# A change to a kernel

A Trainium2 kernel in raw Bass. Each change is traced through the code before it is run; then its result is given, and at the end why.

## The inputs

From the reference program:

~~~python
kernel_name = 'mk_perceiver_d1_seqx_r2_c8b27d'
~~~

The reference program's inputs, by name, type and shape:

~~~text
x: float32 [1, 512, 512]
ctx_1024: float32 [1, 8192, 512]
fside_BxSxS2_0: float32 [1, 512, 8192]
L0_xattn_Wq: float32 [512, 512]
L0_xattn_bq: float32 [512]
L0_xattn_Wk: float32 [512, 512]
L0_xattn_bk: float32 [512]
L0_xattn_Wv: float32 [512, 512]
L0_xattn_bv: float32 [512]
L0_xattn_beta_risk: float32 []
L0_xattn_beta_prio: float32 []
L0_xattn_beta_impl: float32 []
L0_attn_W_qkv: float32 [1536, 512]
L0_attn_b_qkv: float32 [1536]
L0_ffn_gate_w: float32 [8, 512]
L0_ffn_experts_gate_up: float32 [8, 1408, 512]
L0_ffn_experts_down: float32 [8, 512, 704]
L0_ffn_shared_gate_w: float32 [1408, 512]
L0_ffn_shared_up_w: float32 [1408, 512]
L0_ffn_shared_down_w: float32 [512, 1408]
L0_ffn_shared_expert_gate_w: float32 [1, 512]
~~~

## The kernel

This version passes the check below. Parts that the changes do not touch are left out, as marked.

~~~python
from contextlib import ExitStack
import concourse.bass as bass
from concourse import mybir
F32 = mybir.dt.float32
F32R = mybir.dt.float32r
ALU = mybir.AluOpType
ACT = mybir.ActivationFunctionType
AX_X = mybir.AxisListType.X
P = 128
D = 512
S = 512
T = 8192
KC = D // P
ST = S // P
CT = T // P
U = 4
E = 8
NI = 704
GROUPS = E // 2 + 1
GT = 2 * NI // P
MIX = NI // P
WB = 3 * (E // 2) + 1
EPS = 1e-5
# ... lines 24 to 32 stand in the diff
        KB = 1024
        base = 16512
        def at(name, shape, dt, kb):
            return nc.alloc_sbuf_tensor_at(name, shape, dt, offset=base + int(kb * KB))
        def sem(name):
            return scope.enter_context(nc.semaphore(name))
        x = at("x", [P, ST, D], F32, 0)
        ident = at("ident", [P, P], F32, 8)
        ones = at("ones", [P, P], F32, 8.5)
# ... lines 42 to 44 left out
        cols = at("cols", [P, 20], F32, 10)
        stats = at("stats", [P, ST, 6], F32, 10.125)
        mv = at("mv", [P, ST, 2], F32, 10.25)
        std = at("std", [P, ST], F32, 10.3125)
        rstd = at("rstd", [P, ST], F32, 10.34375)
# ... lines 50 to 53 left out
        rinv = at("rinv", [P, ST], F32, 10.5)
        betas = at("betas", [P, 3], F32, 10.53125)
        lg = at("lg", [P, ST, E + 1], F32, 10.5625)
        ex = at("ex", [P, ST, E + 1], F32, 10.75)
        wn = at("wn", [P, ST, E + 1], F32, 11)
        rank = at("rank", [P, ST, E], F32, 11.25)
        qk_hi = at("qk_hi", [P, KC, S], F32R, 12)
        qk_lo = at("qk_lo", [P, KC, S], F32R, 20)
# ... lines 62 to 90 stand in the diff
        qT = at("qT", [P, KC, S], F32, 12)
        kT = at("kT", [P, KC, S], F32, 20)
        v = at("v", [P, ST, D], F32, 32)
        probs = at("probs", [P, ST, S], F32, 40)
        pT = at("pT", [P, ST, S], F32, 48)
# ... lines 96 to 132 stand in the diff
        wT_psum, wT_ready, wb_psum, wb_even, wb_odd = sem("wT_psum"), sem("wT_ready"), sem("wb_psum"), sem("wb_even"), sem("wb_odd")
        whi_ready, wlo_ready, g_psum, u_psum = sem("whi_ready"), sem("wlo_ready"), sem("g_psum"), sem("u_psum")
# ... lines 135 to 141 stand in the diff
        @block.sync
        def _(sp):
            sp.dma_start(x[:, :, :], x_in.rearrange("(t p) d -> p t d", p=P)).then_inc(x_loaded, 16)
            sp.dma_start(wq[:, :, :], wq_in).then_inc(wqk_loaded, 16)
            sp.dma_start(wk[:, :, :], wk_in).then_inc(wqk_loaded, 16)
            for s in range(U):
                sp.dma_start(ring1[:, s, :, :], stream1[s]).then_inc(ring1_full[s], 16)
            with sp.Fori(1, CT // U) as g:
# ... lines 150 to 166 stand in the diff
                    sp.wait_ge(wlo_ready, g * GT + (j - GT + 1))
                    sp.dma_start(raw[:, j, :, :], ffn_in[g * GT + j]).then_inc(raw_full[j], 16)
            for st in range(ST):
                sp.wait_ge(y_ready, st + 1)
                sp.dma_start(out[st * P:(st + 1) * P, :], x[:, st, :]).then_inc(out_stored, 16)
            sp.wait_ge(out_stored, 16 * ST)
        @block.gpsimd
        def _(pool):
            steps = [0]
            def step(ins):
                steps[0] += 1
                ins.then_inc(pool_step, 1)
                pool.wait_ge(pool_step, steps[0])
# ... lines 180 to 183 left out
            step(pool.memset(causal[:, :], 0.0))
            step(pool.affine_select(out=causal[:, :], in_=causal[:, :], compare_op=ALU.is_ge, fill=NEG,
                                    base=0, pattern=[[-1, P]], channel_multiplier=1))
            step(pool.memset(lower[:, :], 1.0))
            low = lower[:, :].rearrange("p (e j) -> p e j", j=E)
            pool.affine_select(out=low, in_=low, compare_op=ALU.is_gt, fill=0.0,
                               base=0, pattern=[[1, E], [-1, E]], channel_multiplier=0).then_inc(consts_ready, 1)
            with pool.Fori(0, CT // U) as g:
                for s in range(U):
# ... lines 193 to 202 stand in the diff
                    pool.wait_ge(whi_ready, g * GT + (j + 1))
                    pool.tensor_tensor(w_lo[:, j % HL, :, :], raw[:, j, :, :], w_hi[:, j % HL, :, :].bitcast(F32),
                                       ALU.subtract).then_inc(wlo_ready, 1)
        @block.scalar
        def _(act):
            act.dma_start(cols[:, 0:16], cols_in).then_inc(small_loaded, 16)
# ... lines 209 to 259 stand in the diff
                act.activation(w_hi[:, j % HL, :, :], raw[:, j, :, :], ACT.Copy).then_inc(whi_ready, 1)
            def silu(g, j):
                act.wait_ge(g_psum, g * GT + (j + 1))
                act.wait_ge(prod_done, g * GT + (j - pair_reuse(j) + 1 + CREDIT))
# ... lines 264 to 278 stand in the diff
            for m in range(0, WB, 2):
                act.wait_ge(wb_psum, m + 1)
                act.activation(wb[:, m, :], ps[:, WB_BANKS[m % 3], :], ACT.Copy).then_inc(wb_even, 1)
            with act.Fori(0, GROUPS - 1) as g:
                group(g, False)
            group(GROUPS - 1, True)
        @block.tensor
        def _(pe):
# ... lines 287 to 300 stand in the diff
                return mm
            def open_sums():
                for b in range(4, 8):
# ... lines 304 to 320 stand in the diff
                    pe.wait_ge(hi1_ready, g * U + (s + 1))
                    pe.wait_ge(att_ready, g * U + (s + 1))
                    for k in range(KC):
                        hi = c_hi[:, s % 2, k * P:(k + 1) * P]
                        pe.matmul(ps[:, s, :], hi, qk_hi[:, k, :], start=(k == 0), stop=False)
                        pe.matmul(ps[:, s, :], hi, qk_lo[:, k, :], start=False, stop=False)
                    pe.wait_ge(lo1_ready, g * U + (s + 1))
                    for k in range(KC):
                        mm = pe.matmul(ps[:, s, :], c_lo[:, s % 2, k * P:(k + 1) * P], qk_hi[:, k, :],
                                       start=False, stop=(k == KC - 1))
                    mm.then_inc(s_psum, 1)
            pe.wait_ge(max_done, CT + 1)
            for q in range(ST):
                mm = pe.transpose(ps[:, 0, q * P:(q + 1) * P], runmax[:, q * P:(q + 1) * P], ident[:, :])
            mm.then_inc(maxT_psum, 1)
            pe.wait_ge(diag_ready, 1)
            for q in range(ST):
# ... lines 338 to 389 stand in the diff
            mm.then_inc(logit_psum, 1)
            def up(g, j):
                n = g * GT
                pe.wait_ge(whi_ready, n + (j + 1))
                pe.wait_ge(wlo_ready, n + (j + 1))
                pe.wait_ge(prod_done, n + (j - pair_reuse(j) + 1 + CREDIT))
                for part, bank, done in ((0, j % 2, g_psum), (1, 2 + j % 2, u_psum)):
                    for k in range(KC):
                        hi, lo = (w[:, j % HL, part, k * P:(k + 1) * P] for w in (w_hi, w_lo))
                        pe.matmul(ps[:, bank, :], hi, l_hi[:, k, :], start=(k == 0), stop=False)
                        pe.matmul(ps[:, bank, :], hi, l_lo[:, k, :], start=False, stop=False)
                        mm = pe.matmul(ps[:, bank, :], lo, l_hi[:, k, :], start=False, stop=(k == KC - 1))
                    mm.then_inc(done, 1)
            def down(g, j):
                pe.wait_ge(h_ready, g * GT + (j + 1))
                for st in range(ST):
                    hi, lo = (h[:, j % 2, st * P:(st + 1) * P] for h in (h_hi, h_lo))
                    for a, b in ((hi, w_hi), (hi, w_lo), (lo, w_hi)):
                        mm = pe.matmul(ps[:, 4 + st, :], a, b[:, j % HL, 2, :], start=False, stop=False,
                                       skip_group_check=True)
                mm.then_inc(down_done, 1)
            pe.wait_ge(split3_ready, KC)
            up(0, 0)
            pe.wait_ge(wn_ready, 1)
            for st in range(ST):
                mm = pe.matmul(ps[0:E + 1, 5, st * P:(st + 1) * P], wn[:, st, :], ident[:, :], start=True, stop=True)
            mm.then_inc(wT_psum, 1)
            pe.wait_ge(wT_ready, 1)
# ... lines 418 to 425 stand in the diff
            def group(g, last):
                for j in range(GT):
                    if j + 1 < GT:
                        up(g, j + 1)
                    elif not last:
                        up(g + 1, 0)
                    down(g, j)
            with pe.Fori(0, GROUPS - 1) as g:
                group(g, False)
            group(GROUPS - 1, True)
        @block.vector
        def _(dve):
            steps = [0]
            def step(ins):
# ... lines 440 to 463 stand in the diff
                ins = dve.tensor_scalar(bkb[:, k, :], ones[:, :], cols[:, 4 + k:5 + k], None, ALU.mult)
            ins.then_inc(bkb_ready, 1)
            dve.wait_ge(ln_ready, ST)
            for st in range(ST):
                ins = dve.tensor_tensor(x[:, st, :], x[:, st, :], bv_b[:, :], ALU.add)
            step(ins)
            step(dve.tensor_tensor(beta[:, :], betas[:, 0:1], betas[:, 1:2], ALU.add))
# ... lines 471 to 484 stand in the diff
                    dve.scalar_tensor_tensor(out=att[:, g * U + s, :], in0=ring1[:, s, 1, :], scalar=beta[:, 0:1],
                                             in1=ps[:, s, :], op0=ALU.mult, op1=ALU.add).then_inc(att_ready, 1)
                    dve.wait_ge(att_ready, g * U + (s + 1 + SB))
                    dve.wait_ge(max_done, g * U + (s + 1))
                    dve.tensor_tensor(runmax[:, :], runmax[:, :], att[:, g * U + s, :], ALU.max).then_inc(max_done, 1)
            dve.wait_ge(maxT_psum, 1)
            step(dve.tensor_reduce(mcol[:, :], ps[:, 0, :].rearrange("p (q c) -> p q c", q=ST), AX_X, ALU.max))
            for q in range(ST):
                ins = dve.tensor_scalar(diag[:, q, :], ident[:, :], mcol[:, q:q + 1], None, ALU.mult)
            ins.then_inc(diag_ready, 1)
            dve.wait_ge(maxb_psum, 1)
# ... lines 496 to 542 stand in the diff
            le = lg[:, :, 0:E]
            step(dve.tensor_reduce(mcol[:, :], le, AX_X, ALU.max))
            step(dve.tensor_tensor(le, le, mcol[:, :].unsqueeze(2).to_broadcast([P, ST, E]), ALU.subtract))
            dve.sem_inc(logit_ready, 1)
            other = le.unsqueeze(2).to_broadcast([P, ST, E, E])
            own = le.unsqueeze(3).to_broadcast([P, ST, E, E])
            gt = cmp_gt[:, :, :].rearrange("p t (e j) -> p t e j", j=E)
            ge = cmp_ge[:, :, :].rearrange("p t (e j) -> p t e j", j=E)
# ... lines 551 to 562 left out
            dve.reciprocal(wn[:, :, E], ex[:, :, E])
            step(dve.tensor_tensor(wn[:, :, 0:E], wn[:, :, 0:E], rinv[:, :].unsqueeze(2).to_broadcast([P, ST, E]),
                                   ALU.mult))
            dve.sem_inc(wn_ready, 1)
            unit = ident[0:E + 1, 0:E + 1]
            pairs = sel[0:E + 1, 0:WB - 1, :].rearrange("p (g a) c -> p g a c", a=3)
            for par in range(2):
                col = unit[:, par:E:2].unsqueeze(2)
                dve.tensor_copy(pairs[:, :, 2 * par, :], col.to_broadcast([E + 1, E // 2, P]))
# ... lines 572 to 578 stand in the diff
            dve.wait_ge(wb_even, (WB + 1) // 2)
            dve.wait_ge(wb_odd, WB // 2)
            def hidden(g, j, weight):
                n = g * GT
                dve.wait_ge(silu_done, n + (j + 1))
                dve.wait_ge(u_psum, n + (j + 1))
                dve.wait_ge(down_done, n + (j - pair_reuse(j) + 1 + CREDIT))
                dve.tensor_tensor(hid32[:, j % 2, :], gated[:, j % 2, :], ps[:, 2 + j % 2, :],
                                  ALU.mult).then_inc(prod_done, 1)
                dve.wait_ge(prod_done, n + (j + 1 + CREDIT))
                dve.tensor_tensor(hid32[:, j % 2, :], hid32[:, j % 2, :], weight, ALU.mult).then_inc(hid_done, 1)
                dve.wait_ge(hid_done, n + (j + 1))
                dve.tensor_copy(h_hi[:, j % 2, :], hid32[:, j % 2, :]).then_inc(hhi_ready, 1)
                dve.wait_ge(hhi_ready, n + (j + 1))
                dve.tensor_tensor(h_lo[:, j % 2, :], hid32[:, j % 2, :], h_hi[:, j % 2, :].bitcast(F32),
                                  ALU.subtract).then_inc(h_ready, 1)
# ... lines 595 to 600 left out
            dve.wait_ge(down_done, GROUPS * GT + CREDIT)
            for st in range(ST):
                dve.tensor_tensor(x[:, st, :], x[:, st, :], ps[:, 4 + st, :], ALU.add).then_inc(y_ready, 1)
def kernel(x, ctx_1024, fside_BxSxS2_0, L0_xattn_Wq, L0_xattn_bq, L0_xattn_Wk, L0_xattn_bk, L0_xattn_Wv, L0_xattn_bv,
# ... lines 605 to 610 left out
    def rows(w):
        w = np.asarray(w)
        return w.reshape(w.shape[0] // P, P, w.shape[1]).transpose(1, 0, 2)
    def columns(b):
        return np.asarray(b).reshape(-1, P).T
    ctx = np.asarray(ctx_1024)[0].reshape(CT, P, KC, P)
# ... lines 617 to 619 left out
    gate_rows = np.concatenate([gu[:, :NI].reshape(-1, D), np.asarray(L0_ffn_shared_gate_w)])
    up_rows = np.concatenate([gu[:, NI:].reshape(-1, D), np.asarray(L0_ffn_shared_up_w)])
    down_rows = np.concatenate([np.asarray(L0_ffn_experts_down).transpose(0, 2, 1).reshape(-1, D),
                                np.asarray(L0_ffn_shared_down_w).T])
    tiles = GROUPS * GT
    def turned(w):
        return w.reshape(tiles, P, KC, P).transpose(0, 3, 2, 1).reshape(tiles, P, D)
    b_qkv = np.asarray(L0_attn_b_qkv)
# ... lines 628 to 635 stand in the diff
        "gate_in": rows(np.concatenate([np.asarray(L0_ffn_gate_w), np.asarray(L0_ffn_shared_expert_gate_w)]).T),
        "ffn_in": np.stack([turned(gate_rows), turned(up_rows), down_rows.reshape(tiles, P, D)], axis=2),
        "cols_in": np.concatenate([columns(L0_xattn_bq), columns(L0_xattn_bk), columns(b_qkv[:2 * D])], axis=1),
        "bv_in": np.asarray(L0_xattn_bv).reshape(1, D),
        "bqkv_in": b_qkv[2 * D:].reshape(1, D),
        "betas_in": np.stack([np.asarray(L0_xattn_beta_risk), np.asarray(L0_xattn_beta_prio),
                              np.asarray(L0_xattn_beta_impl)]).reshape(1, 3),
# ... lines 643 to 651 left out
~~~

## The check

Each version is built for the chip and then run in the instruction-level simulator with its race detector on. The run must end, and the outputs must be finite and agree with the reference within bounds. A version can fail by a data race, a semaphore race, a deadlock, NaN or inf, wrong values, a read of memory that it has not written, or a refusal by the build. The simulator fills memory that was never written with NaN and refuses most reads of bytes that still belong to an earlier tile.

## Change 1, to the kernel above

~~~diff
--- before.py
+++ after.py
@@ -24,9 +24,11 @@
 SCALE = float(D) ** -0.5
 NEG = -1.0e30
 WB_BANKS = (4, 6, 7)
-HL = 3
+HL = 4
+R2 = 4
+DOWN = tuple(reversed(range(ST)))
 SB = 4
-CREDIT = 3
+CREDIT = 4
 def perceiver_layer(nc, x_in, stream1, ctx_in, wq_in, wk_in, wv_in, wqkv_in, gate_in, ffn_in,
                     cols_in, bv_in, bqkv_in, betas_in, out):
     with ExitStack() as scope:
@@ -62,29 +64,32 @@
         runmax = at("runmax", [P, S], F32, 28)
         shift = at("shift", [P, S], F32, 30)
         ring1 = at("ring1", [P, U, 2, D], F32, 32)
-        ring2 = at("ring2", [P, U, D], F32, 48)
-        c_hi = at("c_hi", [P, 2, D], F32R, 56)
-        c_lo = at("c_lo", [P, 2, D], F32R, 60)
-        p32 = at("p32", [P, 2, S], F32, 64)
-        p_hi = at("p_hi", [P, 2, S], F32R, 68)
-        p_lo = at("p_lo", [P, 2, S], F32R, 72)
+        ring2 = at("ring2", [P, R2, 2, D], F32, 48)
+        c_hi = at("c_hi", [P, 2, D], F32R, 68)
+        c_lo = at("c_lo", [P, 2, D], F32R, 72)
+        d_hi = at("d_hi", [P, 2, 2, D], F32R, 12)
+        d_lo = at("d_lo", [P, 2, 2, D], F32R, 20)
+        p32 = at("p32", [P, 2, 2, S], F32, 32)
+        p_hi = at("p_hi", [P, 2, 2, S], F32R, 40)
+        p_lo = at("p_lo", [P, 2, 2, S], F32R, 64)
+        expsum = at("expsum", [P, 2, S], F32, 72)
         att = at("att", [P, CT, S], F32, 76)
-        expsum = at("expsum", [P, S], F32, 204)
         qb = at("qb", [P, S], F32, 204)
         zero16 = at("zero16", [P, P], mybir.dt.bfloat16, 206)
         wq = at("wq", [P, KC, D], F32, 116)
         wk = at("wk", [P, KC, D], F32, 124)
         ln_a = at("ln_a", [P, ST, D], F32, 132)
         lnT_a = at("lnT_a", [P, KC, S], F32, 140)
-        qT_a = at("qT_a", [P, KC, S], F32, 148)
+        wqk = at("wqk", [P, KC, D], F32, 148)
         qk32 = at("qk32", [P, KC, S], F32, 156)
         bkb = at("bkb", [P, KC, P], F32, 164)
+        ub = at("ub", [P, KC, P], F32, 166)
+        cbias = at("cbias", [P, 2 * KC + 1], F32, 168)
         shift_t = at("shift_t", [P, S], F32, 32)
         diag = at("diag", [P, ST, P], F32, 34)
         bv_b = at("bv_b", [P, D], F32, 170)
         wv = at("wv", [P, KC, D], F32, 76)
         wqkv = at("wqkv", [P, KC, 3 * D], F32, 84)
-        rsum_b = at("rsum_b", [P, S], F32, 28)
         ln = at("ln", [P, ST, D], F32, 174)
         lnT = at("lnT", [P, KC, S], F32, 182)
         cT = at("cT", [P, KC, S], F32, 190)
@@ -96,37 +101,39 @@
         bqkv_b = at("bqkv_b", [P, D], F32, 198)
         raw = at("raw", [P, GT, 3, D], F32, 108)
         w_hi = at("w_hi", [P, HL, 3, D], F32R, 12)
-        w_lo = at("w_lo", [P, HL, 3, D], F32R, 30)
-        gated = at("gated", [P, 2, S], F32, 48)
-        hid32 = at("hid32", [P, 2, S], F32, 52)
-        h_hi = at("h_hi", [P, 2, S], F32R, 56)
-        h_lo = at("h_lo", [P, 2, S], F32R, 60)
-        ln3T = at("ln3T", [P, KC, S], F32, 64)
+        w_lo = at("w_lo", [P, HL, 3, D], F32R, 36)
+        h_hi = at("h_hi", [P, 2, S], F32R, 60)
+        h_lo = at("h_lo", [P, 2, S], F32R, 64)
+        gated = at("gated", [P, 2, S], F32, 68)
+        hid32 = at("hid32", [P, 2, S], F32, 72)
+        ln3T = at("ln3T", [P, KC, S], F32, 60)
         l_hi = at("l_hi", [P, KC, S], F32R, 182)
         l_lo = at("l_lo", [P, KC, S], F32R, 190)
         wb = at("wb", [P, WB, S], F32, 76)
-        wT = at("wT", [P, S], F32, 102)
-        sel = at("sel", [P, WB, P], F32, 198)
+        wT_hi = at("wT_hi", [P, S], F32R, 102)
+        wT_lo = at("wT_lo", [P, S], F32R, 104)
+        sel = at("sel", [P, WB, P], F32R, 198)
         cmp_gt = at("cmp_gt", [P, ST, E * E], F32, 72)
         cmp_ge = at("cmp_ge", [P, ST, E * E], F32, 73)
         ps = scope.enter_context(nc.psum_tensor("ps", [P, 8, 512], F32))
         x_loaded, wqk_loaded, small_loaded = sem("x_loaded"), sem("wqk_loaded"), sem("small_loaded")
         wv_loaded, wqkv_loaded, bqkv_loaded, out_stored = sem("wv_loaded"), sem("wqkv_loaded"), sem("bqkv_loaded"), sem("out_stored")
         ring1_full = [sem(f"ring1_full{s}") for s in range(U)]
-        ring2_full = [sem(f"ring2_full{s}") for s in range(U)]
+        ring2_full = [sem(f"ring2_full{s}") for s in range(R2)]
         raw_full = [sem(f"raw_full{s}") for s in range(GT)]
         pool_step, dve_step = sem("pool_step"), sem("dve_step")
         consts_ready = sem("consts_ready")
         var_ready, std_ready, ln_ready = sem("var_ready"), sem("std_ready"), sem("ln_ready")
         lnT_psum, lnT_ready = sem("lnT_psum"), sem("lnT_ready")
-        q_psum, q_ready, qk_psum, qk_ready = sem("q_psum"), sem("q_ready"), sem("qk_psum"), sem("qk_ready")
-        bkb_ready, qb_psum = sem("bkb_ready"), sem("qb_psum")
+        wqk_psum, wqk_ready, qk_psum, qk_ready = sem("wqk_psum"), sem("wqk_ready"), sem("qk_psum"), sem("qk_ready")
+        bkb_ready, bias_psum, ub_ready, qb_psum = sem("bkb_ready"), sem("bias_psum"), sem("ub_ready"), sem("qb_psum")
         hi1_ready, lo1_ready, s_psum = sem("hi1_ready"), sem("lo1_ready"), sem("s_psum")
         att_ready, max_done = sem("att_ready"), sem("max_done")
         maxT_psum, diag_ready, maxb_psum, shift_ready = sem("maxT_psum"), sem("diag_ready"), sem("maxb_psum"), sem("shift_ready")
         shifted, exp_done, p_hi_ready, p_lo_ready, summed = sem("shifted"), sem("exp_done"), sem("p_hi_ready"), sem("p_lo_ready"), sem("summed")
         hi2_ready, lo2_ready, pv_done = sem("hi2_ready"), sem("lo2_ready"), sem("pv_done")
-        sum_psum, cT_ready, o_psum, x_ready = sem("sum_psum"), sem("cT_ready"), sem("o_psum"), sem("x_ready")
+        sum_psum, cT_even, cT_odd, o_psum = sem("sum_psum"), sem("cT_even"), sem("cT_odd"), sem("o_psum")
+        sum_read = sem("sum_read")
         qkv_psum, qk2_ready, v_ready = sem("qkv_psum"), sem("qk2_ready"), sem("v_ready")
         sc_psum, nbias_ready, probs_ready, pT_psum, pT_ready, y_psum = sem("sc_psum"), sem("nbias_ready"), sem("probs_ready"), sem("pT_psum"), sem("pT_ready"), sem("y_psum")
         split3_ready, logit_psum, logit_ready, gexp_ready, wn_ready = sem("split3_ready"), sem("logit_psum"), sem("logit_ready"), sem("gexp_ready"), sem("wn_ready")
@@ -135,7 +142,7 @@
         silu_done, prod_done, hid_done, hhi_ready, h_ready, down_done = sem("silu_done"), sem("prod_done"), sem("hid_done"), sem("hhi_ready"), sem("h_ready"), sem("down_done")
         y_ready = sem("y_ready")
         def split_reuse(j):
-            return 2 if j < 2 else 5 if j == 2 else HL
+            return 3 if j < 3 else 7 if j == 3 else HL
         def pair_reuse(j):
             return 1 if j == 0 else 3 if j == 1 else 2
         block = scope.enter_context(nc.Block())
@@ -150,17 +157,17 @@
                 for s in range(U):
                     sp.wait_ge(att_ready, g * U + (s - U + 1 + SB))
                     sp.dma_start(ring1[:, s, :, :], stream1[g * U + s]).then_inc(ring1_full[s], 16)
-            for s in range(U):
-                sp.dma_start(ring2[:, s, :], ctx_in[s]).then_inc(ring2_full[s], 16)
-            with sp.Fori(1, CT // U) as g:
-                for s in range(U):
-                    sp.wait_ge(lo2_ready, g * U + (s - U + 1))
-                    sp.dma_start(ring2[:, s, :], ctx_in[g * U + s]).then_inc(ring2_full[s], 16)
-            sp.wait_ge(exp_done, 16)
+            for s in range(R2):
+                sp.dma_start(ring2[:, s, :, :], ctx_in[s]).then_inc(ring2_full[s], 16)
+            with sp.Fori(1, CT // 2 // R2) as g:
+                for s in range(R2):
+                    sp.wait_ge(lo2_ready, g * R2 + (s - R2 + 1))
+                    sp.dma_start(ring2[:, s, :, :], ctx_in[g * R2 + s]).then_inc(ring2_full[s], 16)
+            sp.wait_ge(exp_done, 8)
             sp.dma_start(wv[:, :, :], wv_in).then_inc(wv_loaded, 16)
             sp.dma_start(wqkv[:, :, :], wqkv_in).then_inc(wqkv_loaded, 16)
             for j in range(GT):
-                sp.wait_ge(exp_done, 19 + 3 * j)
+                sp.wait_ge(exp_done, (19 + 3 * j + 1) // 2)
                 sp.dma_start(raw[:, j, :, :], ffn_in[j]).then_inc(raw_full[j], 16)
             with sp.Fori(1, GROUPS) as g:
                 for j in range(GT):
@@ -193,10 +200,10 @@
                     pool.wait_ge(hi1_ready, g * U + (s + 1))
                     pool.tensor_tensor(c_lo[:, s % 2, :], ring1[:, s, 0, :], c_hi[:, s % 2, :].bitcast(F32),
                                        ALU.subtract).then_inc(lo1_ready, 1)
-            pool.wait_ge(shift_ready, 1)
-            with pool.Fori(0, CT // U) as g:
-                rows = att[:, bass.ds(g * U, U), :]
-                pool.tensor_tensor(rows, rows, shift[:, :].unsqueeze(1).to_broadcast([P, U, S]),
+            pool.wait_ge(shifted, 1)
+            with pool.Fori(1, CT // 2) as m:
+                rows = att[:, bass.ds(m * 2, 2), :]
+                pool.tensor_tensor(rows, rows, shift[:, :].unsqueeze(1).to_broadcast([P, 2, S]),
                                    ALU.add).then_inc(shifted, 1)
             with pool.Fori(0, GROUPS) as g:
                 for j in range(GT):
@@ -209,51 +216,66 @@
             act.dma_start(betas[:, :], betas_in.to_broadcast([P, 3])).then_inc(small_loaded, 16)
             act.dma_start(gate[:, :, :], gate_in).then_inc(small_loaded, 16)
             act.dma_start(bv_b[:, :], bv_in.to_broadcast([P, D])).then_inc(small_loaded, 16)
-            def root(n):
-                act.wait_ge(var_ready, n)
-                act.activation(std[:, :], mv[:, :, 1], ACT.Sqrt).then_inc(std_ready, 1)
-            def evacuate_lnT(n, to, bank):
-                for k in range(KC):
-                    act.wait_ge(lnT_psum, (n - 1) * KC + k + 1)
-                    act.activation(to[:, k, :], ps[:, bank + k, :], ACT.Copy).then_inc(lnT_ready, 1)
-            root(1)
-            evacuate_lnT(1, lnT_a, 4)
-            act.wait_ge(small_loaded, 64)
-            for e in range(KC):
-                act.wait_ge(q_psum, e + 1)
-                act.activation(qT_a[:, e, :], ps[:, e, :], ACT.Identity, bias=cols[:, e:e + 1]).then_inc(q_ready, 1)
+            def root(n, i, st):
+                act.wait_ge(var_ready, (n - 1) * ST + i + 1)
+                act.activation(std[:, st:st + 1], mv[:, st, 1:2], ACT.Sqrt).then_inc(std_ready, 1)
+            def evacuate_lnT(n, i, st, to, bank):
+                cut = slice(st * P, (st + 1) * P)
+                act.wait_ge(lnT_psum, (n - 1) * ST + i + 1)
+                act.activation(to[:, :, cut], ps[:, bank:bank + KC, cut], ACT.Copy).then_inc(lnT_ready, 1)
+            for st in range(ST):
+                root(1, st, st)
+            for d in range(KC):
+                act.wait_ge(wqk_psum, d + 1)
+                act.activation(wqk[:, d, :], ps[:, d, :], ACT.Copy).then_inc(wqk_ready, 1)
+            for st in range(ST):
+                evacuate_lnT(1, st, st, lnT_a, 4)
             with act.Fori(0, CT // U) as g:
                 for s in range(U):
                     act.wait_ge(s_psum, g * U + (s + 1))
                     act.wait_ge(ring1_full[s], g * 16 + 16)
                     act.activation(c_hi[:, s % 2, :], ring1[:, s, 0, :], ACT.Copy).then_inc(hi1_ready, 1)
             act.wait_ge(s_psum, CT + 2)
-            with act.Fori(0, CT // U) as g:
-                for s in range(U):
-                    act.wait_ge(pv_done, g * U + (s + 1))
+            with act.Fori(0, CT // 2 // R2) as g:
+                for s in range(R2):
+                    m = g * R2 + s
+                    act.wait_ge(summed, g * R2 + (s + 1))
+                    act.wait_ge(shifted, g * R2 + (s + 1))
+                    act.activation(p32[:, s % 2, :, :], att[:, bass.ds(m * 2, 2), :], ACT.Exp).then_inc(exp_done, 1)
+                    act.wait_ge(pv_done, g * R2 + (s + 1))
                     act.wait_ge(ring2_full[s], g * 16 + 16)
-                    act.activation(c_hi[:, s % 2, :], ring2[:, s, :], ACT.Copy).then_inc(hi2_ready, 1)
-                    if s == 0:
-                        act.wait_ge(shifted, g + 1)
-                    act.wait_ge(summed, g * U + (s + 1))
-                    act.activation(p32[:, s % 2, :], att[:, g * U + s, :], ACT.Exp).then_inc(exp_done, 1)
-                    act.wait_ge(exp_done, g * U + (s + 1))
-                    act.activation(p_hi[:, s % 2, :], p32[:, s % 2, :], ACT.Copy).then_inc(p_hi_ready, 1)
-            act.wait_ge(sum_psum, 1)
+                    act.activation(d_hi[:, s % 2, :, :], ring2[:, s, :, :], ACT.Copy).then_inc(hi2_ready, 1)
+                    act.wait_ge(exp_done, g * R2 + (s + 1))
+                    act.activation(p_hi[:, s % 2, :, :], p32[:, s % 2, :, :], ACT.Copy).then_inc(p_hi_ready, 1)
+            act.wait_ge(pv_done, CT // 2 + 2)
             act.dma_start(bqkv_b[:, :], bqkv_in.to_broadcast([P, D])).then_inc(bqkv_loaded, 16)
-            root(2)
-            evacuate_lnT(2, lnT, 4)
+            for k in range(0, KC, 2):
+                act.activation(cT[:, k, :], ps[:, 4 + k, :], ACT.Copy).then_inc(cT_even, 1)
+            root(2, 0, 0)
+            root(2, 1, 1)
+            root(2, 2, 2)
+            evacuate_lnT(2, 0, 0, lnT, 4)
+            root(2, 3, 3)
+            for st in range(1, ST):
+                evacuate_lnT(2, st, st, lnT, 4)
             for j in range(2 * KC):
-                act.wait_ge(qkv_psum, j + 1)
+                act.wait_ge(qkv_psum, ST + j + 1)
                 to = (qT if j < KC else kT)[:, j % KC, :]
-                act.activation(to, ps[:, j, :], ACT.Identity, bias=cols[:, 8 + j:9 + j]).then_inc(qk2_ready, 1)
-            for i in range(ST):
+                act.activation(to, ps[:, (4 + j) % 8, :], ACT.Identity, bias=cols[:, 8 + j:9 + j]).then_inc(qk2_ready, 1)
+            def exponentials(n, i):
                 w = (i + 1) * P
-                act.wait_ge(nbias_ready, i + 1)
+                act.wait_ge(nbias_ready, n + 1)
                 act.activation(probs[:, i, 0:w], ps[:, 4 + i, 0:w], ACT.Exp, bias=nbias[:, i:i + 1], scale=SCALE,
                                accum_out=rowsum[:, i:i + 1]).then_inc(probs_ready, 1)
-                act.wait_ge(pT_psum, i + 1)
+            def evacuate_pT(n, i):
+                w = (i + 1) * P
+                act.wait_ge(pT_psum, n + 1)
                 act.activation(pT[:, i, 0:w], ps[:, i, 0:w], ACT.Copy).then_inc(pT_ready, 1)
+            for n, i in enumerate(DOWN):
+                exponentials(n, i)
+                if n >= 1:
+                    evacuate_pT(n - 1, DOWN[n - 1])
+            evacuate_pT(ST - 1, DOWN[ST - 1])
             def high_parts(g, j):
                 act.wait_ge(down_done, g * GT + (j - split_reuse(j) + 1 + CREDIT))
                 act.wait_ge(raw_full[j], g * 16 + 16)
@@ -264,15 +286,18 @@
                 act.activation(gated[:, j % 2, :], ps[:, j % 2, :], ACT.Silu).then_inc(silu_done, 1)
             def group(g, last):
                 for j in range(GT):
-                    if j + 1 < GT:
-                        high_parts(g, j + 1)
+                    if j + 2 < GT:
+                        high_parts(g, j + 2)
                     elif not last:
-                        high_parts(g + 1, 0)
+                        high_parts(g + 1, j + 2 - GT)
                     silu(g, j)
-            root(3)
+            for n, st in enumerate(DOWN):
+                root(3, n, st)
             act.wait_ge(y_psum, ST)
             high_parts(0, 0)
-            evacuate_lnT(3, ln3T, 0)
+            for n, st in enumerate(DOWN):
+                evacuate_lnT(3, n, st, ln3T, 0)
+            high_parts(0, 1)
             act.wait_ge(logit_ready, 1)
             act.activation(ex[:, :, 0:E], lg[:, :, 0:E], ACT.Exp).then_inc(gexp_ready, 1)
             act.activation(ex[:, :, E], lg[:, :, E], ACT.Exp, scale=-1.0).then_inc(gexp_ready, 1)
@@ -287,14 +312,12 @@
             pe.sem_inc(s_psum, 2)
             pe.sem_inc(pv_done, 2)
             pe.sem_inc(down_done, CREDIT)
-            def turn_ln(n, src, bank):
+            def turn_ln(n, i, st, src, bank):
+                pe.wait_ge(ln_ready, (n - 1) * ST + i + 1)
                 for k in range(KC):
-                    for st in range(ST):
-                        if k == 0:
-                            pe.wait_ge(ln_ready, (n - 1) * ST + st + 1)
-                        mm = pe.transpose(ps[:, bank + k, st * P:(st + 1) * P], src[:, st, k * P:(k + 1) * P],
-                                          ident[:, :])
-                    mm.then_inc(lnT_psum, 1)
+                    mm = pe.transpose(ps[:, bank + k, st * P:(st + 1) * P], src[:, st, k * P:(k + 1) * P],
+                                      ident[:, :])
+                mm.then_inc(lnT_psum, 1)
             def product(bank, width, lhs, rhs, terms):
                 for k in range(terms):
                     mm = pe.matmul(ps[:, bank, 0:width], lhs(k), rhs(k), start=(k == 0), stop=(k == terms - 1))
@@ -304,17 +327,30 @@
                     for q in range(4):
                         pe.matmul(ps[:, b, q * P:(q + 1) * P], zero16[:, :], zero16[:, :], start=(q == 0), stop=False,
                                   skip_group_check=True)
+            pe.wait_ge(wqk_loaded, 32)
+            for d in range(KC):
+                product(d, D, lambda k: wq[:, k, d * P:(d + 1) * P], lambda k: wk[:, k, :], KC).then_inc(wqk_psum, 1)
+            pe.wait_ge(small_loaded, 64)
+            pe.wait_ge(bkb_ready, 1)
+            pe.wait_ge(wqk_ready, 1)
+            for d in range(KC):
+                for c, w, b in ((d, wk, 0), (KC + d, wq, KC)):
+                    for k in range(KC):
+                        pe.matmul(ps[:, 0, c:c + 1], w[:, k, d * P:(d + 1) * P], cols[:, b + k:b + k + 1],
+                                  start=(k == 0), stop=(k == KC - 1))
+            for k in range(KC):
+                mm = pe.matmul(ps[:, 0, 2 * KC:2 * KC + 1], bkb[:, k, :], cols[:, k:k + 1],
+                               start=(k == 0), stop=(k == KC - 1))
+            mm.then_inc(bias_psum, 1)
             pe.wait_ge(consts_ready, 1)
-            turn_ln(1, ln_a, 4)
-            pe.wait_ge(lnT_ready, KC)
-            pe.wait_ge(wqk_loaded, 32)
-            for e in range(KC):
-                product(e, S, lambda k: wq[:, k, e * P:(e + 1) * P], lambda k: lnT_a[:, k, :], KC).then_inc(q_psum, 1)
-            pe.wait_ge(q_ready, KC)
+            for st in range(ST):
+                turn_ln(1, st, st, ln_a, 4)
+            pe.wait_ge(lnT_ready, ST)
+            pe.wait_ge(wqk_ready, KC)
             for d in range(KC):
-                product(4 + d, S, lambda k: wk[:, k, d * P:(d + 1) * P], lambda k: qT_a[:, k, :], KC).then_inc(qk_psum, 1)
-            pe.wait_ge(bkb_ready, 1)
-            product(3, S, lambda k: bkb[:, k, :], lambda k: qT_a[:, k, :], KC).then_inc(qb_psum, 1)
+                product(4 + d, S, lambda k: wqk[:, k, d * P:(d + 1) * P], lambda k: lnT_a[:, k, :], KC).then_inc(qk_psum, 1)
+            pe.wait_ge(ub_ready, 1)
+            product(3, S, lambda k: ub[:, k, :], lambda k: lnT_a[:, k, :], KC).then_inc(qb_psum, 1)
             pe.wait_ge(qk_ready, KC + 1)
             with pe.Fori(0, CT // U) as g:
                 for s in range(U):
@@ -338,52 +374,72 @@
                 mm = pe.matmul(ps[:, 1, q * P:(q + 1) * P], ones[:, :], diag[:, q, :], start=True, stop=True)
             mm.then_inc(maxb_psum, 1)
             open_sums()
-            with pe.Fori(0, CT // U) as g:
-                for s in range(U):
-                    pe.wait_ge(hi2_ready, g * U + (s + 1))
-                    pe.wait_ge(p_hi_ready, g * U + (s + 1))
-                    for d in range(KC):
-                        pe.matmul(ps[:, 4 + d, :], c_hi[:, s % 2, d * P:(d + 1) * P], p_hi[:, s % 2, :],
-                                  start=False, stop=False, skip_group_check=True)
-                    pe.wait_ge(lo2_ready, g * U + (s + 1))
-                    for d in range(KC):
-                        pe.matmul(ps[:, 4 + d, :], c_lo[:, s % 2, d * P:(d + 1) * P], p_hi[:, s % 2, :],
-                                  start=False, stop=False, skip_group_check=True)
-                    pe.wait_ge(p_lo_ready, g * U + (s + 1))
-                    for d in range(KC):
-                        mm = pe.matmul(ps[:, 4 + d, :], c_hi[:, s % 2, d * P:(d + 1) * P], p_lo[:, s % 2, :],
-                                       start=False, stop=False, skip_group_check=True)
-                    mm.then_inc(pv_done, 1)
-            pe.wait_ge(summed, CT + 2)
-            pe.matmul(ps[:, 0, :], ones[:, :], expsum[:, :], start=True, stop=True).then_inc(sum_psum, 1)
+            with pe.Fori(0, CT // 2 // R2) as g:
+                for s in range(R2):
+                    m = g * R2 + (s + 1)
+                    slot = s % 2
+                    def add(a, b):
+                        for t in range(2):
+                            for d in range(KC):
+                                mm = pe.matmul(ps[:, 4 + d, :], a[:, slot, t, d * P:(d + 1) * P], b[:, slot, t, :],
+                                               start=False, stop=False, skip_group_check=True)
+                        return mm
+                    pe.wait_ge(hi2_ready, m)
+                    pe.wait_ge(p_hi_ready, m)
+                    add(d_hi, p_hi)
+                    pe.wait_ge(lo2_ready, m)
+                    add(d_lo, p_hi)
+                    pe.wait_ge(p_lo_ready, m)
+                    add(d_hi, p_lo).then_inc(pv_done, 1)
+            pe.wait_ge(summed, CT // 2 + 2)
+            for st in range(ST):
+                for t in range(2):
+                    mm = pe.matmul(ps[:, 3, st:st + 1], expsum[:, t, st * P:(st + 1) * P], ones[:, 0:1],
+                                   start=(t == 0), stop=(t == 1))
+            mm.then_inc(sum_psum, 1)
             pe.wait_ge(wv_loaded, 16)
-            pe.wait_ge(cT_ready, KC)
-            for st in range(ST):
+            pe.wait_ge(cT_even, KC // 2)
+            pe.wait_ge(cT_odd, KC // 2)
+            for st in range(ST):
+                if st == ST - 1:
+                    pe.wait_ge(sum_read, 1)
                 product(st, D, lambda k: cT[:, k, st * P:(st + 1) * P], lambda k: wv[:, k, :], KC).then_inc(o_psum, 1)
-            turn_ln(2, ln, 4)
-            pe.wait_ge(lnT_ready, 2 * KC)
             pe.wait_ge(wqkv_loaded, 16)
-            for j in range(2 * KC):
-                product(j, S, lambda k: wqkv[:, k, j * P:(j + 1) * P], lambda k: lnT[:, k, :], KC).then_inc(qkv_psum, 1)
-            for st in range(ST):
-                pe.wait_ge(qk2_ready, st + 1)
+            def value(st):
+                pe.wait_ge(lnT_ready, ST + st + 1)
                 product(st, D, lambda k: lnT[:, k, st * P:(st + 1) * P], lambda k: wqkv[:, k, 2 * D:3 * D],
                         KC).then_inc(qkv_psum, 1)
+            for st in range(ST):
+                turn_ln(2, st, st, ln, 4)
+                if st >= 1:
+                    value(st - 1)
+            value(ST - 1)
+            for j in range(2 * KC):
+                if j >= KC:
+                    pe.wait_ge(v_ready, j - KC + 1)
+                product((4 + j) % 8, S, lambda k: wqkv[:, k, j * P:(j + 1) * P], lambda k: lnT[:, k, :],
+                        KC).then_inc(qkv_psum, 1)
             pe.wait_ge(qk2_ready, 2 * KC)
-            for i in range(ST):
+            for i in DOWN:
                 w = (i + 1) * P
                 product(4 + i, w, lambda k: qT[:, k, i * P:(i + 1) * P], lambda k: kT[:, k, 0:w], KC).then_inc(sc_psum, 1)
-            for i in range(ST):
-                pe.wait_ge(probs_ready, i + 1)
-                pe.wait_ge(v_ready, i + 1)
+            def turn_probs(n, i):
+                pe.wait_ge(probs_ready, n + 1)
                 for k in range(i + 1):
                     mm = pe.transpose(ps[:, i, k * P:(k + 1) * P], probs[:, i, k * P:(k + 1) * P], ident[:, :])
                 mm.then_inc(pT_psum, 1)
-                pe.wait_ge(pT_ready, i + 1)
+            def attend(n, i):
+                pe.wait_ge(pT_ready, n + 1)
                 product(4 + i, D, lambda k: pT[:, i, k * P:(k + 1) * P], lambda k: v[:, k, :], i + 1).then_inc(y_psum, 1)
-            turn_ln(3, ln, 0)
-            pe.wait_ge(lnT_ready, 3 * KC)
-            for st in range(ST):
+            for n, i in enumerate(DOWN):
+                turn_probs(n, i)
+                if n >= 1:
+                    attend(n - 1, DOWN[n - 1])
+            attend(ST - 1, DOWN[ST - 1])
+            for n, st in enumerate(DOWN):
+                turn_ln(3, n, st, ln, 0)
+            for n, st in enumerate(DOWN):
+                pe.wait_ge(lnT_ready, 2 * ST + n + 1)
                 for k in range(KC):
                     mm = pe.matmul(ps[:, 4, 16 * st:16 * st + E + 1], ln3T[:, k, st * P:(st + 1) * P], gate[:, k, :],
                                    start=(k == 0), stop=(k == KC - 1))
@@ -418,8 +474,9 @@
             for m in range(WB):
                 if m >= 3:
                     pe.wait_ge(*((wb_odd, (m - 3) // 2 + 1) if m % 2 == 0 else (wb_even, (m - 3) // 2 + 1)))
-                pe.matmul(ps[:, WB_BANKS[m % 3], :], sel[0:E + 1, m, :], wT[0:E + 1, :], start=True,
-                          stop=True).then_inc(wb_psum, 1)
+                bank = ps[:, WB_BANKS[m % 3], :]
+                pe.matmul(bank, sel[0:E + 1, m, :], wT_hi[0:E + 1, :], start=True, stop=False)
+                pe.matmul(bank, sel[0:E + 1, m, :], wT_lo[0:E + 1, :], start=False, stop=True).then_inc(wb_psum, 1)
             pe.wait_ge(wb_even, (WB + 1) // 2)
             pe.wait_ge(wb_odd, WB // 2)
             open_sums()
@@ -440,24 +497,24 @@
                 steps[0] += 1
                 ins.then_inc(dve_step, 1)
                 dve.wait_ge(dve_step, steps[0])
-            def layernorm(n, to):
-                for st in range(ST):
-                    ins = dve.bn_stats(stats[:, st, :], x[:, st, :])
-                step(ins)
-                for st in range(ST):
-                    ins = dve.bn_aggr(mv[:, st, :], stats[:, st, :])
-                step(ins)
-                dve.tensor_scalar(mv[:, :, 1], mv[:, :, 1], EPS, None, ALU.add).then_inc(var_ready, 1)
-                dve.wait_ge(std_ready, n)
-                step(dve.reciprocal(rstd[:, :], std[:, :]))
-                for st in range(ST):
-                    dve.tensor_scalar(to[:, st, :], x[:, st, :], mv[:, st, 0:1], rstd[:, st:st + 1],
-                                      ALU.subtract, ALU.mult).then_inc(ln_ready, 1)
+            def moments(st):
+                step(dve.bn_stats(stats[:, st, :], x[:, st, :]))
+                step(dve.bn_aggr(mv[:, st, :], stats[:, st, :]))
+                dve.tensor_scalar(mv[:, st, 1:2], mv[:, st, 1:2], EPS, None, ALU.add).then_inc(var_ready, 1)
+            def normalize(n, i, st, to):
+                dve.wait_ge(std_ready, (n - 1) * ST + i + 1)
+                step(dve.reciprocal(rstd[:, st:st + 1], std[:, st:st + 1]))
+                dve.tensor_scalar(to[:, st, :], x[:, st, :], mv[:, st, 0:1], rstd[:, st:st + 1],
+                                  ALU.subtract, ALU.mult).then_inc(ln_ready, 1)
             dve.sem_inc(att_ready, SB)
             dve.sem_inc(summed, 2)
             dve.sem_inc(prod_done, CREDIT)
             dve.wait_ge(x_loaded, 16)
-            layernorm(1, ln_a)
+            for st in range(ST):
+                moments(st)
+                if st >= 1:
+                    normalize(1, st - 1, st - 1, ln_a)
+            normalize(1, ST - 1, ST - 1, ln_a)
             dve.wait_ge(consts_ready, 1)
             dve.wait_ge(small_loaded, 64)
             for k in range(KC):
@@ -471,14 +528,20 @@
             step(dve.tensor_tensor(beta[:, :], beta[:, :], betas[:, 2:3], ALU.subtract))
             dve.memset(zero16[:, :], 0.0)
             dve.memset(runmax[:, :], -3.0e38).then_inc(max_done, 1)
+            dve.wait_ge(bias_psum, 1)
+            step(dve.tensor_copy(cbias[:, :], ps[:, 0, 0:2 * KC + 1]))
+            for k in range(KC):
+                ins = dve.tensor_scalar(ub[:, k, :], ones[:, :], cbias[:, KC + k:KC + k + 1], None, ALU.mult)
+            ins.then_inc(ub_ready, 1)
             for d in range(KC):
                 dve.wait_ge(qk_psum, d + 1)
-                step(dve.tensor_scalar(qk32[:, d, :], ps[:, 4 + d, :], SCALE, None, ALU.mult))
+                step(dve.tensor_scalar(qk32[:, d, :], ps[:, 4 + d, :], cbias[:, d:d + 1], SCALE, ALU.add, ALU.mult))
                 step(dve.tensor_copy(qk_hi[:, d, :], qk32[:, d, :]))
                 dve.tensor_tensor(qk_lo[:, d, :], qk32[:, d, :], qk_hi[:, d, :].bitcast(F32),
                                   ALU.subtract).then_inc(qk_ready, 1)
             dve.wait_ge(qb_psum, 1)
-            dve.tensor_scalar(qb[:, :], ps[:, 3, :], SCALE, None, ALU.mult).then_inc(qk_ready, 1)
+            dve.tensor_scalar(qb[:, :], ps[:, 3, :], cbias[:, 2 * KC:2 * KC + 1], SCALE, ALU.add,
+                              ALU.mult).then_inc(qk_ready, 1)
             with dve.Fori(0, CT // U) as g:
                 for s in range(U):
                     dve.wait_ge(s_psum, g * U + (s + 1 + 2))
@@ -496,47 +559,60 @@
             step(dve.tensor_tensor(shift_t[:, :], ps[:, 1, :], qb[:, :], ALU.add))
             dve.tensor_tensor(shift[:, :], qb[:, :], shift_t[:, :], ALU.subtract).then_inc(shift_ready, 1)
             dve.wait_ge(shift_ready, 1)
-            step(dve.memset(expsum[:, :], 0.0))
-            with dve.Fori(0, CT // U) as g:
-                for s in range(U):
-                    dve.wait_ge(hi2_ready, g * U + (s + 1))
-                    dve.tensor_tensor(c_lo[:, s % 2, :], ring2[:, s, :], c_hi[:, s % 2, :].bitcast(F32),
+            dve.tensor_tensor(att[:, 0:2, :], att[:, 0:2, :], shift[:, :].unsqueeze(1).to_broadcast([P, 2, S]),
+                              ALU.add).then_inc(shifted, 1)
+            step(dve.memset(expsum[:, :, :], 0.0))
+            with dve.Fori(0, CT // 2 // R2) as g:
+                for s in range(R2):
+                    m = g * R2 + (s + 1)
+                    slot = s % 2
+                    dve.wait_ge(hi2_ready, m)
+                    dve.tensor_tensor(d_lo[:, slot, :, :], ring2[:, s, :, :], d_hi[:, slot, :, :].bitcast(F32),
                                       ALU.subtract).then_inc(lo2_ready, 1)
-                    dve.wait_ge(p_hi_ready, g * U + (s + 1))
-                    dve.tensor_tensor(p_lo[:, s % 2, :], p32[:, s % 2, :], p_hi[:, s % 2, :].bitcast(F32),
+                    dve.wait_ge(p_hi_ready, m)
+                    dve.tensor_tensor(p_lo[:, slot, :, :], p32[:, slot, :, :], p_hi[:, slot, :, :].bitcast(F32),
                                       ALU.subtract).then_inc(p_lo_ready, 1)
-                    dve.wait_ge(summed, g * U + (s + 2))
-                    dve.tensor_tensor(expsum[:, :], expsum[:, :], p32[:, s % 2, :], ALU.add).then_inc(summed, 1)
+                    dve.wait_ge(summed, g * R2 + (s + 2))
+                    dve.tensor_tensor(expsum[:, :, :], expsum[:, :, :], p32[:, slot, :, :], ALU.add).then_inc(summed, 1)
+            dve.wait_ge(pv_done, CT // 2 + 2)
+            for k in range(1, KC, 2):
+                dve.tensor_copy(cT[:, k, :], ps[:, 4 + k, :]).then_inc(cT_odd, 1)
             dve.wait_ge(sum_psum, 1)
-            step(dve.reciprocal(rsum_b[:, :], ps[:, 0, :]))
-            for k in range(KC):
-                dve.tensor_tensor(cT[:, k, :], ps[:, 4 + k, :], rsum_b[:, :], ALU.mult).then_inc(cT_ready, 1)
+            dve.reciprocal(rinv[:, :], ps[:, 3, 0:ST]).then_inc(sum_read, 1)
+            dve.wait_ge(sum_read, 1)
             for st in range(ST):
                 dve.wait_ge(o_psum, st + 1)
-                ins = dve.tensor_tensor(x[:, st, :], x[:, st, :], ps[:, st, :], ALU.add)
-            step(ins)
-            layernorm(2, ln)
+                step(dve.scalar_tensor_tensor(out=x[:, st, :], in0=ps[:, st, :], scalar=rinv[:, st:st + 1],
+                                              in1=x[:, st, :], op0=ALU.mult, op1=ALU.add))
+                moments(st)
+                if st >= 1:
+                    normalize(2, st - 1, st - 1, ln)
+            normalize(2, ST - 1, ST - 1, ln)
             dve.wait_ge(bqkv_loaded, 16)
             for st in range(ST):
-                dve.wait_ge(qkv_psum, 2 * KC + st + 1)
+                dve.wait_ge(qkv_psum, st + 1)
                 dve.tensor_tensor(v[:, st, :], ps[:, st, :], bqkv_b[:, :], ALU.add).then_inc(v_ready, 1)
-            for i in range(ST):
+            for n, i in enumerate(DOWN):
                 w = (i + 1) * P
-                dve.wait_ge(sc_psum, i + 1)
+                dve.wait_ge(sc_psum, n + 1)
                 step(dve.tensor_tensor(ps[:, 4 + i, i * P:w], ps[:, 4 + i, i * P:w], causal[:, :], ALU.add))
                 step(dve.tensor_reduce(mcol[:, i:i + 1], ps[:, 4 + i, 0:w], AX_X, ALU.max))
                 dve.tensor_scalar(nbias[:, i:i + 1], mcol[:, i:i + 1], -SCALE, None, ALU.mult).then_inc(nbias_ready, 1)
-            for i in range(ST):
-                dve.wait_ge(probs_ready, i + 1)
+            for n, i in enumerate(DOWN):
+                dve.wait_ge(probs_ready, n + 1)
                 step(dve.reciprocal(rinv[:, i:i + 1], rowsum[:, i:i + 1]))
-                dve.wait_ge(y_psum, i + 1)
+                dve.wait_ge(y_psum, n + 1)
                 step(dve.scalar_tensor_tensor(out=x[:, i, :], in0=ps[:, 4 + i, :], scalar=rinv[:, i:i + 1],
                                               in1=x[:, i, :], op0=ALU.mult, op1=ALU.add))
-            layernorm(3, ln)
-            for k in range(KC):
-                dve.wait_ge(lnT_ready, 2 * KC + k + 1)
-                step(dve.tensor_copy(l_hi[:, k, :], ln3T[:, k, :]))
-                dve.tensor_tensor(l_lo[:, k, :], ln3T[:, k, :], l_hi[:, k, :].bitcast(F32),
+                moments(i)
+                if n >= 1:
+                    normalize(3, n - 1, DOWN[n - 1], ln)
+            normalize(3, ST - 1, DOWN[ST - 1], ln)
+            for n, st in enumerate(DOWN):
+                cut = slice(st * P, (st + 1) * P)
+                dve.wait_ge(lnT_ready, 2 * ST + n + 1)
+                step(dve.tensor_copy(l_hi[:, :, cut], ln3T[:, :, cut]))
+                dve.tensor_tensor(l_lo[:, :, cut], ln3T[:, :, cut], l_hi[:, :, cut].bitcast(F32),
                                   ALU.subtract).then_inc(split3_ready, 1)
             dve.wait_ge(logit_psum, 1)
             step(dve.tensor_copy(lg[:, :, :], ps[:, 4, 0:16 * ST].rearrange("p (t c) -> p t c", c=16)[:, :, 0:E + 1]))
@@ -572,7 +648,9 @@
                 ins = dve.tensor_copy(pairs[:, :, 1, par * 64:par * 64 + 64], col.to_broadcast([E + 1, E // 2, 64]))
             step(dve.tensor_copy(sel[0:E + 1, WB - 1, :], unit[:, E:E + 1].to_broadcast([E + 1, P])))
             dve.wait_ge(wT_psum, 1)
-            dve.tensor_copy(wT[0:E + 1, :], ps[0:E + 1, 5, :]).then_inc(wT_ready, 1)
+            step(dve.tensor_copy(wT_hi[0:E + 1, :], ps[0:E + 1, 5, :]))
+            dve.tensor_tensor(wT_lo[0:E + 1, :], ps[0:E + 1, 5, :], wT_hi[0:E + 1, :].bitcast(F32),
+                              ALU.subtract).then_inc(wT_ready, 1)
             for m in range(1, WB, 2):
                 dve.wait_ge(wb_psum, m + 1)
                 dve.tensor_copy(wb[:, m, :], ps[:, WB_BANKS[m % 3], :]).then_inc(wb_odd, 1)
@@ -628,8 +706,8 @@
     given = {
         "x_in": np.asarray(x)[0],
         "stream1": stream1,
-        "ctx_in": ctx.reshape(CT, P, D),
-        "wq_in": rows(np.asarray(L0_xattn_Wq).T),
+        "ctx_in": ctx.reshape(CT // 2, 2, P, D).transpose(0, 2, 1, 3),
+        "wq_in": rows(L0_xattn_Wq),
         "wk_in": rows(L0_xattn_Wk),
         "wv_in": rows(np.asarray(L0_xattn_Wv).T),
         "wqkv_in": rows(np.asarray(L0_attn_W_qkv).T),
~~~

### Trace

1. Hunks in order.
- Constants: `HL` 4, `R2` 4, `DOWN` = (3,2,1,0), `CREDIT` 4.
- SBUF map: `ring2` 48–64 KiB, `c_hi` 68–72, `c_lo` 72–76, `d_hi` 12–20, `d_lo` 20–28, `p32` 32–40, `p_hi` 40–48, `p_lo` 64–72, `expsum` 72–76; new `wqk`, `ub`, `cbias`.
- FFN map: `w_hi` 12–36, `w_lo` 36–60, `ln3T` 60–68, F32R `wT_hi`, `wT_lo`, `sel`; new semaphores.
- `split_reuse`: 3, 7, 4.
- SP: `ring2` in pairs, `exp_done` counts halved.
- Pool: shift per pair.
- ACT, PE, DVE: per-tile layernorm, `wqk` and bias matmuls, paired PV loop, row sums in bank 3, V before Q/K, `DOWN` order, split `wT`.
- Host: paired `ctx_in`, `wq_in` untransposed.

2. Opening phase. PE fills banks 0–3 (`wqk_psum` 1–4) and ACT copies them. The bias matmuls rewrite bank 0 after `wait_ge(wqk_ready, 1)`. Their groups follow one another, and by the Trainium skill, PSUM — Partial Sum Buffer, a start flag clears bits, not data, so finished columns survive. The copy to `cbias` is stepped before `qk_ready`, and PE reopens bank 0 after `qk_ready` 5. Algebra: `wqk` = WqᵀWk, `cbias[0:4]` = Wkᵀbq, `cbias[4:8]` = Wqᵀbk, `cbias[8]` = bk·bq; these match the additions to `qk32` and `qb`.

3. Does the per-tile transpose collide with its evacuation? `turn_ln(1, st)` writes columns `st*128` onward of banks 4–7 on all 128 partitions and increments `lnT_psum` once. `evacuate_lnT(1, 0, 0)` waits `lnT_psum >= 1` and reads `ps[:, 4:8, 0:128]`. PE goes on to `turn_ln(1, 1, 1)`, whose only wait is `ln_ready >= 2`; it writes `ps[:, 4+k, 128:256]`. DVE raises `ln_ready` 2 after `std_ready` 2, which ACT gives before any evacuation. PE's wait on `lnT_ready` comes after the whole loop. So nothing orders ACT's read of banks 4–7 against PE's next writes to them. The same page states that two engines on one bank × quadrant collide even at disjoint columns. The old code evacuated bank `4+k` while PE wrote bank `4+k+1`. PE reaches these transposes late, after the weight and bias matmuls, when all `ln_ready` counts are likely met, so they run back to back while ACT reads tile 0. This is a PSUM bank conflict.

4. The pattern repeats. In round 2, `value(0)` waits `lnT_ready` 5 only after `turn_ln(2,1,1)` is issued, so evacuation 0 is unordered with it; evacuation 1 (`lnT_psum` 6) is unordered with `turn_ln(2,2,2)`. In round 3 the four `turn_ln(3, …, 0)` run on banks 0–3 with no `lnT_ready` wait between them.

5. PV loop aliases. `d_hi`/`d_lo` overlay `qk_hi`/`qk_lo`: ACT waits `s_psum >= CT + 2` = 66 first, and DVE's `d_lo` follows `hi2_ready`. `p32` overlays `ring1`, `shift_t` and `diag`: the first Exp waits `shifted` 1, raised after `shift_ready`, which follows the last reads of those. `expsum` overlays `c_lo`, last read by PE before `s_psum` 66, which DVE waited for. `ring2` at 48–64 has no earlier tenant.

6. PV counts. `shifted`: DVE gives 1, Pool waits 1 and gives 31, total 32; pair m waits m+1. `summed` starts at 2; Exp m waits m+1, so pair m−2 has been added (m=2 needs 3, after pair 0). `p_lo` of pair m−2 precedes that add on DVE's queue, whose printed order was the same before; `d_hi` waits `pv_done` m+1, covering PE on pair m−2, and `p_hi` follows it. Final waits 34 = 2 + 32. SP refills slot s after `lo2_ready` (g−1)·4+s+1.

7. `att` overlays. `wv` and `wqkv` cover 76–108 KiB, rows 0–15, pairs 0–7: `exp_done` 8. `raw[j]` ends at 114+6j KiB, rows up to 18+3j: j=0 needs 10 pairs and waits 10; j=10 needs 25 and waits 25. Both counts hold.

8. Tail of cross attention. ACT copies banks 4 and 6, DVE banks 5 and 7, after `pv_done` 34. Bank 3 takes the row sums; `product(3)` waits `sum_read`. `turn_ln(2)` follows `cT_even` and `cT_odd`. `value(st)` rewrites bank st after `lnT_ready` 5+st, which descends from DVE's stepped read of that bank. Q/K for j≥4 wait `v_ready`; j<4 follow `lnT_ready` 8. `qkv_psum` runs 1–4 for V and 5–12 for Q/K, as ACT expects.

9. Self attention in `DOWN` order. `turn_probs(0,3)` writes bank 3 after `qk2_ready` 8. `attend` needs all of `v`: PE waited `v_ready` 4 at j=7. `attend(n)` rewrites bank 4+i after `probs_ready`. `turn_ln(3,0,3)` writes banks 0–3 after `attend(3,0)` waited `pT_ready` 4. `ln3T` at 60–68 follows `p_lo` and `ring2`, both finished. `high_parts(0,0)` follows `y_psum` 4; `w_lo` over `v`, `probs` and `pT` follows `whi_ready`.

10. FFN ring with four slots. j%4 gives slot 3 at j=3 and 7, slot 0 at 0, 4, 8. For the next group, j=0 reuses j=8 (distance 3) and j=3 reuses j=7 (distance 7), matching `split_reuse`. With credit 4, `high_parts(0,3)` waits 3−7+1+4 = 1, met. Deadlock? Before `silu(g,j)` ACT runs `high_parts(j+2)`, needing, for j from 2 to 8, `down(j−2)`. At j=9, `high_parts(g+1,0)` needs `down(g,8)`, which needs `silu(8)` and `up(g,9)`, both already served. At j=10, `high_parts(g+1,1)` needs `down(g,9)`, after `up(g,10)`, served. No cycle forms. The DVE group loop is left out.

11. F32R `sel` and `wT` parts are written by DVE copies and subtraction like `l_hi`; for a 9-row F32R matmul the Trainium skill does not say. `h_hi` over `ln3T` is written after `u_psum`, later than the gate matmuls.

12. Weighing. Counts, overlays and algebra close. The fault met first is step 3: ACT's read of banks 4–7 is unordered with PE's transposes into other columns of the same banks, on every schedule, and again in rounds 2 and 3. The open point is whether the detector works by bank or by byte; by byte, the version would pass. The forecast is a PSUM bank conflict at the first `evacuate_lnT`.

Verdict before the run: it fails with a data race (chance of passing: 33 in 100).

### Result

The version failed with a data race.

~~~text
PsumBankConflict: PSUM bank conflict (core 0): Activation READ(ps) and the earlier PE WRITE(ps) both use PSUM bank 4, partitions 0-31, and nothing orders them: the earlier instruction is PE instruction #65 and engine Activation is only synchronized with PE instructions through #56.
Prior Instruction I-985 :  PE Matmult wait:S[ln_ready]>=4 out=[dt.float32@ps_set+2432:[[4096, 128], [1, 128]]] in=[dt.float32@ident_50_set:[[128, 128], [1, 128]], dt.float32@ln_a_89_set+1536:[[2048, 128], [1, 128]]] start_tensor_calc=True stop_tensor_calc=True is_transpose=True tile_size=(128, 128) tile_position=(0, 0) 
Current Instruction I-512 : ACT Activation wait:S[lnT_psum]>=1 out=[dt.float32@lnT_a_90_set:[[2048, 128], [512, 4], [1, 128]]] in=[dt.float32@ps_set+2048:[[4096, 128], [512, 4], [1, 128]], 0, 1, 0] func=ActivationFunctionType.Copy  update:S[lnT_ready]++1
~~~

## Trying a fix

Step 3 found this fault, and step 4 its repeats. ACT's `lnT_psum` 1 covers PE through #56, tile 0's last transpose. PE #65 is tile 3's first, into bank 4 at `ps_set+2432`. `turn_ln` must wait for the preceding evacuation; waiting in ACT would deadlock round 2 against `value(0)`.

~~~diff
--- before.py
+++ after.py
@@ -315,4 +315,6 @@
             def turn_ln(n, i, st, src, bank):
                 pe.wait_ge(ln_ready, (n - 1) * ST + i + 1)
+                if i >= 1:
+                    pe.wait_ge(lnT_ready, (n - 1) * ST + i)
                 for k in range(KC):
                     mm = pe.transpose(ps[:, bank + k, st * P:(st + 1) * P], src[:, st, k * P:(k + 1) * P],
~~~

Each later transpose tile now follows the read of the tile before it, in all three rounds. The waited counts are 1 to 3, 5 to 7 and 9 to 11, and ACT gives each from transposes already issued, so no cycle forms; `root(2, 2, 2)` needs only `o_psum` 3, issued earlier. Other bank handovers recount clean. What remains is a fault hidden later, such as the F32R `sel` products or the left-out lines. Chance of passing: 80 in 100.

The patched version passed the check.

The run confirms that ordering each `turn_ln` behind the preceding evacuation clears the conflict in all three rounds; the patched version was not run on a chip. The patch cures the fault and gives up the overlap of transposes with evacuation. "would deadlock round 2" holds where `evacuate_lnT(2, 0, 0)` waits for the transposes of tile 2 or a later tile, which PE issues after `value(0)`; a wait for tile 1 would not deadlock there. "needs only `o_psum` 3" is false: DVE's queue also waits `std_ready` 5, from `root(2, 0, 0)`.

## Why change 1 failed

The rule is in the Trainium skill, PSUM — Partial Sum Buffer: two engines must be ordered per bank × quadrant, even at disjoint columns. Before the change, the k-outer loop filled a whole bank before `lnT_psum` rose, so ACT read a bank that PE had left. With the failing layout, by that page, a chip would raise a collision error and could return wrong reads whenever the two overlap in time (not run).

The trace in hindsight. Step 3 decided it, and it holds. It named tile 1 as the example; the message names tile 3, equally unordered. The doubt of step 12, bank or byte, is settled: for two engines in PSUM the detector works by bank and quadrant. The failing run did not reach the repeats in step 4; the patched version orders them through the same helper. Step 10 left the DVE group loop unseen, and step 11 left the 9-row F32R matmul open; the patched version builds and simulates with both, which settles nothing about the chip. Step 6 leaned on DVE queue order for the `p_lo` read of `p32` ahead of the add that raises `summed`; the patched version keeps those lines and passes.

To carry over. When a change pipelines PE writes and their evacuation tile by tile, list the PSUM banks that each tile writes and each copy reads. Different columns of one bank and quadrant still need a semaphore between the two engines, or a bank per tile.
